# A change to a kernel

A Trainium2 kernel in Tile for eight cores. Each change is traced through the code before it is run; then its result is given, and at the end why.

## The inputs

From the reference program:

~~~python
kernel_name = 'mk_vit_tower_d1_tok_img1024_r4_1e1252'
~~~

The reference program's inputs, by name, type and shape, before any split over the cores:

~~~text
x: bfloat16 [8, 3, 256, 256]
L0_tok_scharr: bfloat16 [2, 1, 3, 3]
L0_attn_norm1_w: bfloat16 [256]
L0_attn_norm1_b: bfloat16 [256]
L0_attn_norm2_w: bfloat16 [256]
L0_attn_norm2_b: bfloat16 [256]
L0_attn_wq: bfloat16 [256, 256]
L0_attn_wk: bfloat16 [256, 256]
L0_attn_wv: bfloat16 [256, 256]
L0_attn_wo: bfloat16 [256, 256]
L0_attn_w1: bfloat16 [1024, 256]
L0_attn_b1: bfloat16 [1024]
L0_attn_w2: bfloat16 [256, 1024]
L0_attn_b2: bfloat16 [256]
L0_attn_ls1: bfloat16 [256]
L0_attn_ls2: bfloat16 [256]
L0_ffn_gate_w: bfloat16 [16, 256]
L0_ffn_w1: bfloat16 [16, 128, 256]
L0_ffn_w3: bfloat16 [16, 128, 256]
L0_ffn_w2: bfloat16 [16, 256, 128]
L0_ffn_sw1: bfloat16 [128, 256]
L0_ffn_sw3: bfloat16 [128, 256]
L0_ffn_sw2: bfloat16 [256, 128]
~~~

## The kernel

This version passes the check below.

~~~python
import numpy as np
from concourse import bass, mybir
F32 = mybir.dt.float32
F32R = mybir.dt.float32r
BF16 = mybir.dt.bfloat16
ALU = mybir.AluOpType
ACTF = mybir.ActivationFunctionType
AX = mybir.AxisListType
NEG = -1.0e30
EPS = 1e-5
GRAY = (0.2989, 0.587, 0.114)
def input_shard_spec():
    e8 = ("core_a", "core_b", "hbm")
    return {
        "x": (e8, None, None, None),
        "L0_attn_w1": (e8, None),
        "L0_attn_w2": (None, e8),
        "L0_ffn_w1": (e8, None, None),
        "L0_ffn_w3": (e8, None, None),
        "L0_ffn_w2": (e8, None, None),
    }
def _bf16(a):
    import ml_dtypes
    return np.ascontiguousarray(a).astype(ml_dtypes.bfloat16)
def _consts():
    p = np.arange(128)
    dst = p[:, None] - p[None, :]
    c = np.where((dst >= 0) & (dst < 125), 0.0, NEG)
    w = np.where(p[None, :] >= p[:, None] + 4, 0.0, NEG)
    inv = 1.0 / 10000.0 ** (np.arange(0, 16, 2, dtype=np.float32) / 16)
    fr = np.arange(256, dtype=np.float32)[:, None] * inv[None, :]
    emb = np.concatenate([fr, fr], axis=1)
    cos, sin = np.cos(emb), np.sin(emb)
    sgn = np.concatenate([-np.ones(8), np.ones(8)])
    cosT = np.tile(cos.T, (8, 1))
    sinT = np.tile((sin * sgn[None, :]).T, (8, 1))
    late = np.concatenate([w, c, w.T, c.T, cosT, sinT], axis=1)
    f = np.zeros((128, 26), np.float32)
    f[:, 0] = (p // 16) % 2 == 0
    f[:, 1] = (p // 16) % 2 == 1
    f[:, 2] = p % 32 == 16
    f[:, 3] = p % 32 == 0
    f[:, 4] = -0.5
    for dj in range(3):
        for ch in range(3):
            f[dj * 3 + ch, 8 + dj:26:3] = 0.5 * GRAY[ch]
            f[dj * 3 + ch, 6] = dj != 0
            f[dj * 3 + ch, 7] = dj != 2
    sel = np.kron(np.eye(8), np.ones((1, 128)))
    gs = []
    for g in GRAY:
        hi = float(_bf16(np.float32([g]))[0])
        gs += [hi, float(_bf16(np.float32([np.float32(g) - np.float32(hi)]))[0])]
    return _bf16(late), f, _bf16(sel), gs
class _InOrder:
    def __init__(self, tc, eng):
        self._tc, self._eng = tc, eng
    def __getattr__(self, name):
        f = getattr(self._eng, name)
        def call(*a, **k):
            r = f(*a, **k)
            return self._tc.keep_in_program_order(r)
        return call
def kernel(tc, ins, outs):
    nc = tc.nc
    ins = {k: v[tuple(slice(None) for _ in v.shape)] for k, v in ins.items()}
    out = outs[0][:, :, :]
    V, S, G, T = (_InOrder(tc, e) for e in (nc.vector, nc.scalar, nc.gpsimd, nc.tensor))
    GF = nc.gpsimd
    cl, cf, csel, gs = _consts()
    d_cl = nc.inline_tensor(cl, name="const_late")
    d_cf = nc.inline_tensor(cf, name="const_f")
    d_sel = nc.inline_tensor(csel, name="const_sel")
    x = ins["x"]
    grp = [list(range(8))]
    with (
        tc.sbuf_pool(name="sb", bufs=1) as sb,
        tc.sbuf_pool(name="rot", bufs=4) as rot,
        tc.psum_pool(name="ps", bufs=8) as psp,
        tc.tile_pool(name="dr", bufs=1, space=bass.MemoryType.DRAM) as drp,
    ):
        def st(name, shape, dt=BF16):
            return sb.tile(shape, dt, name=name)
        def bank(dt=F32):
            return psp.tile([128, 512 if dt in (F32, F32R) else 1024], dt, name="b", tag="b")
        xs = st("xs", [128, 3, 2, 256])
        xv = x.rearrange("b c (i p) w -> (b c) p i w", p=128)
        sch = ins["L0_tok_scharr"]
        scb = st("scb", [128, 18])
        xh = st("xh", [9, 2, 256])
        cF = st("cF", [128, 26], F32)
        cG = st("cG", [128, 6, 128])
        SP = _InOrder(tc, nc.sync)
        S.dma_start(out=scb[:], in_=bass.AP(sch.tensor, sch.offset, [[0, 128], [1, 18]]))
        S.preload_act_table(ACTF.Exp)
        SP.dma_start(out=xs[:, 0], in_=xv[0])
        SP.dma_start(out=xs[:, 1], in_=xv[1])
        SP.dma_start(out=xs[:, 2], in_=xv[2])
        SP.dma_start(out=cF[:], in_=d_cf[:, :])
        SP.dma_start(out=xh[:].rearrange("p r w -> p (r w)"),
                     in_=bass.AP(x.tensor, x.offset + 127 * 256 - 1, [[1, 3], [65536, 3], [1, 512]]))
        wq = st("wqn", [128, 4, 2, 256])
        def load_w(n):
            SP.dma_start(out=wq[:, n], in_=ins["L0_attn_" + ("wq", "wk", "wv", "wo")[n]].rearrange("(a p) d -> p a d", p=128))
        load_w(0)
        load_w(1)
        vec = st("vec", [8, 128])
        vec2 = st("vec2", [4, 128])
        vrow = {}
        def load_v(names):
            for n in names:
                r = len(vrow)
                vrow[n] = 2 * r
                t = vec[2 * r:2 * r + 2] if r < 4 else vec2[2 * r - 8:2 * r - 6]
                SP.dma_start(out=t, in_=ins["L0_attn_" + n].rearrange("(a p) -> a p", p=128))
        load_v(("norm1_w", "norm1_b", "ls1", "ls2"))
        load_w(2)
        sw = st("sw", [128, 3, 256])
        SP.dma_start(out=sw[:, 0], in_=ins["L0_ffn_sw1"][:, :])
        SP.dma_start(out=sw[:, 1], in_=ins["L0_ffn_sw3"][:, :])
        SP.dma_start(out=sw[:, 2].rearrange("p (a h) -> p a h", a=2),
                     in_=ins["L0_ffn_sw2"].rearrange("(a p) h -> p a h", p=128))
        gw = st("gw", [16, 256])
        SP.dma_start(out=gw[:], in_=ins["L0_ffn_gate_w"][:, :])
        mw = st("mw", [128, 2, 3, 256])
        SP.dma_start(out=mw[:, :, 0], in_=ins["L0_ffn_w1"].rearrange("e h d -> h e d"))
        SP.dma_start(out=mw[:, :, 1], in_=ins["L0_ffn_w3"].rearrange("e h d -> h e d"))
        for e in range(2):
            SP.dma_start(out=mw[:, e, 2].rearrange("p (a h) -> p a h", a=2),
                         in_=ins["L0_ffn_w2"][e].rearrange("(a p) h -> p a h", p=128))
        cL = st("cL", [128, 512 + 512])
        SP.dma_start(out=cL[:], in_=d_cl[:, :])
        fw1 = st("fw1", [128, 256])
        SP.dma_start(out=fw1[:], in_=ins["L0_attn_w1"][:, :])
        fw2 = st("fw2", [128, 2, 128])
        SP.dma_start(out=fw2[:], in_=ins["L0_attn_w2"].rearrange("(a p) f -> p a f", p=128))
        load_w(3)
        load_v(("norm2_w", "norm2_b"))
        zz = st("zz", [128, 256])
        sm4 = st("sm4", [128, 4, 128])
        gr = st("gr", [128, 2, 258], F32R)
        hb = st("hb", [9, 2, 2, 128], F32R)
        Mz = st("Mz", [128, 2, 2, 288])
        va = st("va", [128, 2, 16, 17])
        ones = st("ones", [1, 128])
        V.memset(zz[:], 0.0)
        V.memset(sm4[:], 0.0)
        V.memset(gr[:, :, 0:1].bitcast(F32), 0.0)
        V.memset(gr[:, :, 257:258].bitcast(F32), 0.0)
        V.memset(hb[:].bitcast(F32), 0.0)
        V.memset(va[:, :, :, 16:17], 1.0)
        V.memset(ones[:], 1.0)
        for k, off, val in ((0, 0, 1.0), (1, 1, 0.5), (2, 0, 0.5), (3, -1, 0.5)):
            G.affine_select(sm4[:, k], sm4[:, k], [[1, 128]], ALU.not_equal, val, base=-off, channel_multiplier=-1)
        ident = sm4[:, 0]
        b1r = st("b1r", [128, 128])
        brow = st("brow", [1, 2, 256])
        sel = st("sel", [128, 1024])
        xhm = st("xhm", [9, 2, 256], F32R)
        scf = st("scf", [128, 18], F32)
        for n in range(6):
            V.tensor_scalar(cG[:, n], ident, gs[n], None, ALU.mult)
        V.tensor_copy(scf[:], scb[:])
        bm = st("bm", [128, 6, 128], F32R)
        def spin(n):
            w_ = bank()
            for _ in range(n):
                T.matmul(w_[:, 0:256], zz[:, 0:128], zz[:], start=True, stop=True)
        def spinb(n, w_):
            for _ in range(n):
                T.matmul(w_[:, 0:256], zz[:, 0:128], zz[:], start=True, stop=True)
        spin(12)
        pgr = [bank(), bank()]
        for n in range(6):
            for i in range(2):
                T.matmul(pgr[i][:, 0:256], cG[:, n], xs[:, n // 2, i], start=n == 0, stop=n == 5)
        tmps = [st("bt%d" % q, [128, 128]) for q in range(6)]
        sc = lambda q, di: scf[:, (q // 3) * 9 + di * 3 + q % 3:(q // 3) * 9 + di * 3 + q % 3 + 1]
        for q in range(6):
            S.activation(tmps[q][:], sm4[:, 1], ACTF.Copy, scale=sc(q, 0))
        for i in range(2):
            S.copy(gr[:, i, 1:257], pgr[i][:, 0:256])
        def band(q, di):
            V.scalar_tensor_tensor(bm[:, q] if di == 2 else tmps[q][:], sm4[:, di + 1], sc(q, di), tmps[q][:], ALU.mult, ALU.add)
        hs = st("hs", [9, 18], F32)
        band(0, 1)
        band(1, 1)
        band(0, 2)
        band(2, 1)
        band(1, 2)
        V.tensor_tensor(hs[:], scb[0:9, :], cF[0:9, 8:26], ALU.mult)
        band(2, 2)
        with nc.allow_low_precision(reason="sums with one nonzero term"):
            for side, di, col in ((0, 2, 127), (1, 0, 0)):
                V.tensor_reduce(hb[:, side, :, col], hs[:].rearrange("p (o i j) -> p o i j", o=2, i=3)[:, :, di],
                                AX.X, ALU.add)
        for q in (3, 4):
            band(q, 1)
        for q in (3, 4):
            band(q, 2)
        V.memset(Mz[:], 0.0)
        tg = [st("tg%d" % k, [128, 128]) for k in range(2)]
        for k in range(2):
            G.tensor_scalar(tg[k][:], sm4[:, k + 2], sc(5, k + 1), None, ALU.mult)
        G.tensor_tensor(tg[0][:], tg[0][:], tg[1][:], ALU.add)
        G.tensor_tensor(bm[:, 5], tg[0][:], tmps[5][:], ALU.add)
        G.tensor_copy(xhm[:], xh[:])
        G.tensor_scalar(xhm[:, :, 0:1], xh[:, :, 0:1], cF[0:9, 6:7], None, ALU.mult)
        G.tensor_scalar(xhm[:, :, 255:256], xh[:, :, 255:256], cF[0:9, 7:8], None, ALU.mult)
        G.memset(b1r[:], 0.0)
        G.memset(sel[:], 0.0)
        G.dma_start(out=b1r[0:8], in_=ins["L0_attn_b1"].rearrange("(a p) -> a p", p=128))
        G.dma_start(out=brow[:, 0], in_=ins["L0_attn_b2"].rearrange("(a d) -> a d", a=1))
        G.dma_start(out=brow[:, 1], in_=ins["L0_attn_ls2"].rearrange("(a d) -> a d", a=1))
        G.dma_start(out=sel[0:8], in_=d_sel[:, :])
        eb = [bank() for _ in range(2)]
        ecol = lambda i, o: eb[i][:, o * 256:o * 256 + 256]
        wT = st("wT", [128, 4, 2, 256])
        wR = st("wR", [128, 2, 2, 256])
        def wtrans(n0, ns=2):
            wp = bank(BF16)
            for n in range(ns):
                for k in range(2):
                    for a in range(2):
                        T.transpose(wp[:, n * 512 + k * 256 + a * 128:n * 512 + k * 256 + a * 128 + 128],
                                    wq[:, n0 + n, a, k * 128:k * 128 + 128], ident)
            return wp
        def convmm(q, i):
            T.matmul(ecol(i, q // 3), bm[:, q], gr[:, i, q % 3:q % 3 + 256], start=q == 0, stop=True, skip_group_check=True)
        wqk = wtrans(0)
        S.copy(wT[:, 0:2].rearrange("p n k e -> p (n k e)"), wqk[:])
        identr = st("identr", [128, 128], F32R)
        V.tensor_copy(identr[:], ident)
        for q in range(3):
            for i in range(2):
                convmm(q, i)
        for i in range(2):
            for o in range(2):
                T.matmul(ecol(i, o), hb[:, i, o], xhm[:, 1 - i], start=False, stop=True, skip_group_check=True)
            for q in range(3, 6):
                convmm(q, i)
        wpv = wtrans(2, 1)
        h = st("h", [128, 2, 256], F32)
        ab = st("ab", [128, 2, 2, 256], F32)
        xin = st("xin", [128, 2, 256], F32R)
        xn = st("xn", [128, 2, 256])
        for i, o in ((0, 0), (0, 1), (1, 0), (1, 1)):
            S.activation(ab[:, i, o], ecol(i, o), ACTF.Abs)
        def bn(src, name):
            b = st("bn" + name, [128, 6], F32)
            V.bn_stats(b[:], src)
            return b
        def aggr(b, name):
            mv = st("mv" + name, [128, 2], F32)
            V.bn_aggr(mv[:], b[:])
            return mv
        def rpow(eng, dst, src, n):
            eng.tensor_tensor(dst, src, cF[:, 4:5].to_broadcast([128, n]), ALU.pow)
        def rstd(b, name):
            return rstd2(aggr(b, name), name)
        def rstd2(mv, name):
            ve = st("ve" + name, [128, 1], F32)
            r_ = st("r" + name, [128, 1], F32)
            V.tensor_scalar(ve[:], mv[:, 1:2], EPS, None, ALU.add)
            rpow(GF, r_[:], ve[:], 1)
            return mv, r_
        rr, mvs, ves = [], [], []
        def outer(i):
            mv = aggr(bns[i], "o%d" % i)
            ve = st("veo%d" % i, [128, 2], F32)
            r_ = st("rro%d" % i, [128, 2], F32)
            V.tensor_scalar(ve[:, 1:2], mv[:, 1:2], 1.0 + EPS, EPS * EPS, ALU.mult, ALU.add)
            V.tensor_scalar(ve[:, 0:1], mv[:, 1:2], EPS, None, ALU.add)
            rpow(G, r_[:, 1:2], ve[:, 1:2], 1)
            mvs.append(mv)
            ves.append(ve)
            rr.append(r_)
        V.tensor_tensor(h[:, 0], ab[:, 0, 0], ab[:, 0, 1], ALU.add)
        bns = [bn(h[:, 0], "0")]
        V.tensor_tensor(h[:, 1], ab[:, 1, 0], ab[:, 1, 1], ALU.add)
        outer(0)
        bns.append(bn(h[:, 1], "1"))
        outer(1)
        for i in range(2):
            rpow(G, rr[i][:, 0:1], ves[i][:, 0:1], 1)
        for i in range(2):
            G.tensor_scalar(xin[:, i], h[:, i], mvs[i][:, 0:1], rr[i][:, 0:1], ALU.subtract, ALU.mult)
        vecT = st("vecT", [128, 12], F32)
        def vtrans(src, r0, n):
            vp = bank(BF16)
            T.transpose(vp[:, 0:n], src[:], ident[0:n, 0:n])
            S.copy(vecT[:, r0:r0 + n], vp[:, 0:n])
        vtrans(vec, 0, 8)
        vc = lambda k, j: vecT[:, vrow[k] + j:vrow[k] + j + 1]
        def xnorm(i):
            V.tensor_scalar(xn[:, i], h[:, i], mvs[i][:, 0:1], rr[i][:, 1:2], ALU.subtract, ALU.mult)
        src = wqk[:].rearrange("p (h two e) -> p h two e", two=2, e=8)
        dst = wR[:].rearrange("p n k (h two e) -> p (n k h) two e", two=2, e=8)
        S.copy(dst[:, :, 0], src[:, :, 1])
        S.copy(dst[:, :, 1], src[:, :, 0])
        S.copy(wT[:, 2].rearrange("p k e -> p (k e)"), wpv[:, 0:512])
        swT = st("swT", [128, 768])
        gwT = st("gwT", [128, 2, 16], F32R)
        spin(5)
        sp = bank(BF16)
        for m in range(3):
            for dk in range(2):
                T.transpose(sp[:, m * 256 + dk * 128:m * 256 + dk * 128 + 128],
                            sw[:, m, dk * 128:dk * 128 + 128], ident)
        for dk in range(2):
            T.transpose(sp[:, 768 + dk * 16:768 + dk * 16 + 16], gw[:, dk * 128:dk * 128 + 128], ident[0:16, 0:16])
        S.copy(swT[:], sp[:, 0:768])
        ml = st("ml", [128, 2, 768])
        def mtrans(e):
            mp = bank(BF16)
            for m in range(3):
                for dk in range(2):
                    T.transpose(mp[:, m * 256 + dk * 128:m * 256 + dk * 128 + 128],
                                mw[:, e, m, dk * 128:dk * 128 + 128], ident)
            return mp
        mp0 = mtrans(0)
        S.copy(ml[:, 0], mp0[:, 0:768])
        mp1 = mtrans(1)
        xnorm(0)
        mWC = cL[:, 0:256]
        mC = cL[:, 128:256]
        mWCt = cL[:, 256:512]
        mCt = cL[:, 384:512]
        h1 = st("h1", [128, 2, 256])
        q0 = st("q0", [128, 2, 2, 256])
        kt = st("kt", [128, 2, 2, 256])
        tsl = [slice(0, 128), slice(128, 256)]
        def tr2(src, idm=None, dt=BF16):
            p = bank(dt)
            for dk in range(2):
                T.transpose(p[:, dk * 128:dk * 128 + 128], src[:, dk * 128:dk * 128 + 128], ident if idm is None else idm)
            return p
        def affine_v(p, dst, i, wk, bk):
            for dk in range(2):
                V.tensor_scalar(dst[:, dk, tsl[i]], p[:, dk * 128:dk * 128 + 128], vc(wk, dk), vc(bk, dk), ALU.mult, ALU.add)
        def qkmm(i):
            pb = [bank(), bank()]
            for u, wsrc in enumerate((wT, wR)):
                for n in range(2):
                    for et in range(2):
                        for dk in range(2):
                            c = (n * 2 + et) * 128
                            T.matmul(pb[u][:, c:c + 128], wsrc[:, n, dk, et * 128:et * 128 + 128], h1[:, dk, tsl[i]],
                                     start=dk == 0, stop=dk == 1)
            return pb
        def rope(i, pb):
            b3 = [128, 4, 128]
            ta = rot.tile(b3, BF16, name="ropa", tag="ropa")
            tb = rot.tile(b3, BF16, name="ropb", tag="ropb")
            qk = rot.tile(b3, BF16, name="qk", tag="qk")
            v4 = lambda t: t[:].rearrange("p (a t) -> p a t", a=4)
            V.tensor_tensor(ta[:], v4(pb[0]), cL[:, 512:768][:, tsl[i]].unsqueeze(1).to_broadcast(b3), ALU.mult)
            V.tensor_tensor(tb[:], v4(pb[1]), cL[:, 768:1024][:, tsl[i]].unsqueeze(1).to_broadcast(b3), ALU.mult)
            V.tensor_tensor(qk[:], ta[:], tb[:], ALU.add)
            for par in range(2):
                V.tensor_scalar(q0[:, :, par, tsl[i]], qk[:, 0:2], cF[:, par:par + 1], None, ALU.mult)
            for par in range(2):
                S.activation(kt[:, :, par, tsl[i]], qk[:, 2:4], ACTF.Identity, bias=cF[:, 2 + par:3 + par],
                             scale=cF[:, par:par + 1])
        def vmm(i, pv):
            for dk in range(2):
                T.matmul(pv[:, i * 256:i * 256 + 256], h1[:, dk, tsl[i]], wT[:, 2, dk], start=i == 0 and dk == 0, stop=True,
                         skip_group_check=True)
        def vcopy(i, pv):
            S.copy(va[:, i, :, 0:16], pv[:, i * 256:i * 256 + 256].rearrange("p (h e) -> p h e", e=16))
        p0 = tr2(xn[:, 0])
        affine_v(p0, h1, 0, "norm1_w", "norm1_b")
        xnorm(1)
        p1_ = tr2(xn[:, 1])
        pb0 = qkmm(0)
        for dk in range(2):
            S.activation(h1[:, dk, tsl[1]], p1_[:, dk * 128:dk * 128 + 128], ACTF.Identity, bias=vc("norm1_b", dk),
                         scale=vc("norm1_w", dk))
        S.copy(gwT[:].rearrange("p k e -> p (k e)"), sp[:, 768:800])
        S.copy(ml[:, 1], mp1[:, 0:768])
        for a in range(2):
            V.tensor_scalar(fw2[:, a], fw2[:, a], vc("ls2", a), None, ALU.mult)
        fl = st("fl", [128, 512])
        fp = bank(BF16)
        for dk in range(2):
            T.transpose(fp[:, dk * 128:dk * 128 + 128], fw1[:, dk * 128:dk * 128 + 128], ident)
            T.transpose(fp[:, 256 + dk * 128:256 + dk * 128 + 128], fw2[:, dk], ident)
        pb1 = qkmm(1)
        S.copy(fl[:], fp[:, 0:512])
        for a in range(2):
            V.tensor_scalar(wq[:, 3, a], wq[:, 3, a], vc("ls1", a), None, ALU.mult)
        rope(0, pb0)
        fall = st("fall", [128, 8, 512])
        mall = st("mall", [128, 8, 1536])
        b2l = st("b2l", [1, 256])
        GF.tensor_tensor(b2l[:], brow[:, 0], brow[:, 1], ALU.mult)
        at = st("at", [128, 2, 256])
        qm = st("qm", [128, 2, 2, 256])
        def mm1(o_, l, r_, first=False):
            T.matmul(o_, l, r_, start=first, stop=True, skip_group_check=True)
        def mview(i):
            return Mz[:, i, :, 16:272].rearrange("p e (a j r) -> p e j a r", a=2, j=4)[:, :, :, :, 0]
        def masks(bk, i, m):
            for j in range(len(bk)):
                w_ = m.shape[1]
                mm1(bk[j][:].rearrange("p (h s) -> p h s", s=w_), ident, m.unsqueeze(1).to_broadcast([128, 512 // w_, w_]))
        def pass1(i, ets, sb_, js=range(4)):
            ts = slice(i * 128, i * 128 + 128)
            nb = i + 1
            n = 0
            for et in ets:
                for par in range(2):
                    for j in js:
                        rows = slice(32 * j, 32 * j + 32)
                        mm1(sb_[j][:, n:n + 128 * nb], q0[rows, et, par, ts], kt[rows, et, par, 0:128 * nb], n == 0)
                    n += 128 * nb
            masks([sb_[j] for j in js], i, mWC if i else mC)
            return sb_
        def rowmax(i, ets, sb_, js):
            for j in js:
                o_ = mview(i)[:, :, j] if i == 0 else mview(i)[:, ets[0], j]
                src = sb_[j][:].rearrange("p (h s) -> p h s", s=128 * (i + 1))
                if i == 0:
                    src = src.rearrange("p (e a) s -> p e a s", e=2)
                V.tensor_reduce(o_, src, AX.X, ALU.max, negate=True)
        def shiftq(i, ets, mb, full=False):
            sl = [(et, par) for et in ets for par in range(2)]
            if full:
                for n, (et, par) in enumerate(sl):
                    mm1(mb[:, n * 128:n * 128 + 128], ident, q0[:, et, par, tsl[i]], n == 0)
            for n, (et, par) in enumerate(sl):
                mm1(mb[:, n * 128:n * 128 + 128], Mz[:, i, et, par * 144:par * 144 + 128], ident, n == 0 and not full)
        def addq(i, ets, mb, full=False):
            e0, e1 = ets[0], ets[-1] + 1
            d, m_ = qm[:, e0:e1, :, tsl[i]], mb[:, 0:256 * len(ets)].rearrange("p (e a t) -> p e a t", a=2, t=128)
            if full:
                S.copy(d, m_)
            else:
                V.tensor_tensor(d, m_, q0[:, e0:e1, :, tsl[i]], ALU.add)
        def scoreT(i, ets, qb, js=range(4)):
            ts = slice(i * 128, i * 128 + 128)
            n = 0
            for et in ets:
                for par in range(2):
                    for blk in range(i + 1):
                        for j in js:
                            rows = slice(32 * j, 32 * j + 32)
                            mm1(qb[j][:, n:n + 128], kt[rows, et, par, blk * 128:blk * 128 + 128], qm[rows, et, par, ts], n == 0)
                        n += 128
        pt = {k: st("pt%d%d" % k, [128, 4, 512]) for k in ((0, 0), (1, 0), (1, 1))}
        def expT(i, ets, qb, j):
            masks([qb[j]], i, mWCt if i else mCt)
            expo(i, ets, qb, j)
        def expo(i, ets, qb, j):
            S.activation(pt[i, ets[0]][:, j], qb[j][:], ACTF.Exp, scale=0.25)
        def pvmm(i, ets, po):
            nb = i + 1
            p_ = pt[i, ets[0]]
            for n, et in enumerate(ets):
                for j in range(4):
                    for par in range(2):
                        hd = n * 8 + j * 2 + par
                        for blk in range(nb):
                            c = ((n * 2 + par) * nb + blk) * 128
                            T.matmul(po[:, hd * 17:hd * 17 + 17], p_[:, j, c:c + 128], va[:, blk, et * 8 + j * 2 + par],
                                     start=blk == 0, stop=blk == nb - 1)
        def anorm(i, ets, po):
            nh = 8 * len(ets)
            pr = po[:, 0:nh * 17].rearrange("p (h e) -> p h e", e=17)
            rc = rot.tile([128, 16, 1], F32, name="rc", tag="rc")
            V.reciprocal(rc[:, 0:nh], pr[:, :, 16:17])
            yield
            e0 = ets[0] * 128
            V.tensor_tensor(at[:, i, e0:e0 + nh * 16].rearrange("p (h e) -> p h e", e=16), pr[:, :, 0:16],
                            rc[:, 0:nh].to_broadcast([128, nh, 16]), ALU.mult)
            yield
        aT = st("aT", [128, 2, 256])
        hx = st("hx", [128, 2, 256], F32R)
        xn2 = st("xn2", [128, 2, 256])
        h2 = st("h2", [128, 2, 256])
        gf = st("gf", [128, 2, 1024])
        hp = st("hp", [128, 2, 256], F32)
        def wo_tr(i, k, p):
            T.transpose(p[:, k * 64:k * 64 + 64].bitcast(BF16), at[:, i, k * 128:k * 128 + 128], ident)
        def wo_cp(i, p):
            (S.copy if i else V.tensor_copy)(aT[:, :, tsl[i]], p[:, 0:128].bitcast(BF16).rearrange("p (k t) -> p k t", k=2))
        def wo_mm(i, pw):
            for k in range(2):
                T.matmul(pw[:, 0:256], aT[:, k, tsl[i]], wT[:, 3, k], start=False, stop=k == 1)
        def wo_in(i, pw):
            T.matmul(pw[:, 0:256], identr[:], xin[:, i], start=True, stop=False)
        def resid(i, pw):
            b_ = bn(pw[:, 0:256], "2%d" % i)
            yield
            mv = aggr(b_, "2%d" % i)
            yield
            yield rstd2(mv, "2%d" % i)
        def hsum(i, pw):
            V.tensor_tensor(hx[:, i], pw[:, 0:256], h[:, i], ALU.add)
        def xnorm2(i, pw, mr):
            V.tensor_scalar(xn2[:, i], pw[:, 0:256], mr[0][:, 0:1], mr[1][:], ALU.subtract, ALU.mult)
        def ffn_bias(pf):
            for half in range(2):
                T.matmul(pf[half][:], b1r[:], sel[:, half * 512:half * 512 + 512], start=True, stop=True, skip_group_check=True)
        def tr2n(i, p):
            for dk in range(2):
                T.transpose(p[:, dk * 64:dk * 64 + 64].bitcast(BF16), xn2[:, i, dk * 128:dk * 128 + 128], ident)
            return p[:, 0:128].bitcast(BF16)
        def ffn_up(i, pf):
            for half in range(2):
                for z in range(4):
                    r = half * 4 + z
                    for dk in range(2):
                        mm1(pf[half][:, z * 128:z * 128 + 128], fall[:, r, dk * 128:dk * 128 + 128], h2[:, dk, tsl[i]])
        def gelu(i, pf):
            for half in range(2):
                S.activation(gf[:, i, half * 512:half * 512 + 512], pf[half][:], ACTF.Gelu)
        def ffn_down(i, half, pf2):
            if half == 0:
                T.matmul(pf2[:, 0:256], identr[:], hx[:, i], start=True, stop=False)
                T.matmul(pf2[:, 0:256], ones[:], b2l[:], start=False, stop=False)
            for r in range(4 * half, 4 * half + 4):
                T.matmul(pf2[:, 0:256], gf[:, i, r * 128:r * 128 + 128], fall[:, r, 256:512], start=False, stop=r == 7)
        xT = st("xT", [128, 2, 256])
        xTr = st("xTr", [128, 2, 256], F32R)
        cbs = st("cbs", [128, 2, 2048])
        PIECES = ((0, 0, 256), (1, 0, 256))
        res = [st("res%d" % k, [128, c1 - c0]) for k, (i, c0, c1) in enumerate(PIECES)]
        def ln3a(i, pf2):
            return rstd(bn(pf2[:, 0:256], "3%d" % i), "3%d" % i)
        def hcopy(i, pf2):
            S.copy(hp[:, i], pf2[:, 0:256])
        def xnorm3(i, pf2, mr):
            mv, r_ = mr
            xf = rot.tile([128, 256], F32R, name="xf", tag="xf")
            V.tensor_scalar(xf[:], pf2[:, 0:256], mv[:, 0:1], r_[:], ALU.subtract, ALU.mult)
            return xf
        def xtr(i, xf, p):
            for dk in range(2):
                T.transpose(p[:, dk * 128:dk * 128 + 128].bitcast(F32R), xf[:, dk * 128:dk * 128 + 128], identr[:])
            V.tensor_copy(xT[:, :, tsl[i]], p[:, 0:256].rearrange("p (k t) -> p k t", k=2))
        def xtr_r(i, p):
            S.copy(xTr[:, :, tsl[i]], p[:, 0:256].rearrange("p (k t) -> p k t", k=2))
        def gmm(i, pg):
            for dk in range(2):
                mm1(pg[:, i * 16:i * 16 + 16], xTr[:, dk, tsl[i]], gwT[:, dk], i == 0 and dk == 0)
        def gate(i, pg):
            f16 = lambda n, dt=F32, w=16: st(n + str(i), [128, w], dt)
            v8, lx, th, dn, ex, sm, cb = f16("v8", w=8), f16("lx"), f16("th"), f16("dn"), f16("ex"), f16("sm", w=1), f16("cb", BF16)
            L = pg[:, i * 16:i * 16 + 16]
            V.max(v8[:], L)
            yield cb
            V.tensor_scalar(lx[:], L, v8[:, 0:1], None, ALU.subtract)
            S.activation(th[:], lx[:], ACTF.Tanh, scale=0.5)
            yield cb
            V.tensor_scalar(dn[:], th[:], -1.0, 1.0, ALU.mult, ALU.add)
            yield cb
            V.reciprocal(dn[:], dn[:])
            yield cb
            V.scalar_tensor_tensor(ex[:], th[:], 1.0, dn[:], ALU.add, ALU.mult)
            yield cb
            V.scalar_tensor_tensor(ex[:], L, v8[:, 3:4], ex[:], ALU.is_ge, ALU.mult, accum_out=sm[:])
            yield cb
            V.reciprocal(sm[:], sm[:])
            yield cb
            V.tensor_scalar(cb[:], ex[:], sm[:], None, ALU.mult)
            yield cb
        def wexp(q):
            return [swT[:]] if q < 0 else [mall[:, 2 * q + z // 2, (z % 2) * 768:(z % 2) * 768 + 768] for z in range(4)]
        def up_begin(i, q, nb):
            if q < 0:
                b_ = nb()
                return [b_[:, 0:128], b_[:, 128:256]]
            return [nb()[:], nb()[:]]
        def up_half(i, q, ph, u):
            for z, w_ in enumerate(wexp(q)):
                for dk in range(2):
                    mm1(ph[u][:, z * 128:z * 128 + 128], w_[:, u * 256 + dk * 128:u * 256 + dk * 128 + 128],
                        xT[:, dk, tsl[i]], z == 0 and dk == 0 and (q >= 0 or u == 0))
        def silu(i, q, ph):
            n = 128 if q < 0 else 512
            si = rot.tile([128, 512], BF16, name="si", tag="si")
            S.activation(si[:, 0:n], ph[0], ACTF.Silu)
            return si
        def act(i, q):
            n = 128 if q < 0 else 512
            return st("ac%d_%d" % (i, q + 1), [128, n])
        def glu(i, q, ph, si):
            ac = act(i, q)
            V.tensor_tensor(ac[:], ph[1], si[:, 0:128 if q < 0 else 512], ALU.mult)
            return ac
        dcb = [drp.tile([16, 128], BF16, name="dcb%d" % i) for i in range(2)]
        scb_ = [st("cbT%d" % i, [16, 128]) for i in range(2)]
        def spread(i, cb, p):
            pv = p[0:16, 256 + i * 64:256 + i * 64 + 64].bitcast(BF16)
            T.transpose(pv, cb[:], ident)
            S.copy(scb_[i][:], pv)
            SP.dma_start(out=dcb[i][:], in_=scb_[i][:])
            for hf in range(2):
                src = dcb[i][8 * hf:8 * hf + 8, :]
                SP.dma_start(out=cbs[:, i, hf * 1024:hf * 1024 + 1024],
                             in_=src.rearrange("e t -> (e t)").unsqueeze(0).to_broadcast([128, 1024]))
        def weigh(i, q, ac):
            V.tensor_tensor(ac[:], ac[:], cbs[:, i, q * 512:q * 512 + 512], ALU.mult)
        def down(i, q, ac, acc, first=False, c0=0, c1=256):
            for z, w_ in enumerate(wexp(q)):
                mm1(acc[:, i * 256 + c0:i * 256 + c1], ac[:, z * 128:z * 128 + 128], w_[:, 512 + c0:512 + c1], first and z == 0)
        def finish(i, acc, res, c0=0, c1=256):
            V.tensor_tensor(res[:], acc[:, i * 256 + c0:i * 256 + c1], hp[:, i, c0:c1], ALU.add)
        both = (0, 1)
        pv = bank()
        vmm(0, pv)
        vmm(1, pv)
        wpo = wtrans(3, 1)
        sb0 = [bank() for _ in range(4)]
        vtrans(vec2, 8, 4)
        vcopy(0, pv)
        vcopy(1, pv)
        S.copy(wT[:, 3].rearrange("p k e -> p (k e)"), wpo[:, 0:512])
        pass1(0, both, sb0)
        rope(1, pb1)
        with tc.collective(replica_groups=grp, shared_outs=[fall[:], mall[:]], sems=2) as cc:
            s0, s1 = cc.sems
            i0 = cc.remote_dma_broadcast_einops(fall[:], fl[:], remote_sem=s0, repeat="R p f -> S p R f")
            i1 = cc.remote_dma_broadcast_einops(mall[:], ml[:].rearrange("p e f -> p (e f)"), remote_sem=s1,
                                                repeat="R p f -> S p R f")
            cc.wait_inc(s0, i0, acquire=[fall[:]])
            cc.wait_inc(s1, i1, acquire=[mall[:]])
        R = [bank() for _ in range(8)]
        B = [R[0], R[3], R[6], R[7], R[4], R[2], R[1], R[5]]
        e0, e1 = (0,), (1,)
        sb10 = [B[0], B[6], B[5], B[1]]
        qb0 = [B[4], B[7], B[2], B[3]]
        rowmax(0, both, sb0, range(4))
        pass1(1, e0, sb10)
        shiftq(0, both, B[4], True)
        addq(0, both, B[4], True)
        rowmax(1, e0, sb10, range(4))
        scoreT(0, both, qb0)
        for j in range(4):
            expT(0, both, qb0, j)
        shiftq(1, e0, B[4])
        sb11 = sb10
        pass1(1, e1, sb11, (0, 1))
        addq(1, e0, B[4])
        rowmax(1, e1, sb11, (0, 1))
        pass1(1, e1, sb11, (2, 3))
        rowmax(1, e1, sb11, (2, 3))
        qb10 = [B[7], B[2], B[3], B[4]]
        scoreT(1, e0, qb10)
        for j in range(4):
            expT(1, e0, qb10, j)
        B = [B[5], B[0], B[1], B[6], B[4], B[2], B[7], B[3]]
        shiftq(1, e1, B[1])
        addq(1, e1, B[1])
        qb11 = [B[3], B[0], B[6], B[5]]
        pvmm(0, both, B[2])
        an0 = anorm(0, both, B[2])
        next(an0)
        next(an0)
        scoreT(1, e1, qb11)
        expT(1, e1, qb11, 0)
        expT(1, e1, qb11, 1)
        expT(1, e1, qb11, 2)
        wo_tr(0, 0, B[7])
        wo_tr(0, 1, B[7])
        wo_cp(0, B[7])
        expT(1, e1, qb11, 3)
        wo_in(0, B[4])
        wo_mm(0, B[4])
        pvmm(1, e0, B[1])
        an1 = anorm(1, e0, B[1])
        rs0 = resid(0, B[4])
        next(rs0)
        next(an1)
        next(rs0)
        next(an1)
        mr0 = next(rs0)
        hsum(0, B[4])
        pf0, pf1 = [B[3], B[0]], [B[6], B[5]]
        ffn_bias(pf0)
        pvmm(1, e1, B[2])
        wo_tr(1, 0, B[7])
        S.preload_act_table(ACTF.Gelu)
        wo_in(1, B[1])
        ffn_bias(pf1)
        an1 = anorm(1, e1, B[2])
        next(an1)
        next(an1)
        xnorm2(0, B[4], mr0)
        wo_tr(1, 1, B[7])
        wo_cp(1, B[7])
        pn0 = tr2n(0, B[4])
        wo_mm(1, B[1])
        affine_v(pn0, h2, 0, "norm2_w", "norm2_b")
        rs1 = resid(1, B[1])
        next(rs1)
        next(rs1)
        mr1 = next(rs1)
        ffn_up(0, pf0)
        gelu(0, pf0)
        hsum(1, B[1])
        ffn_down(0, 0, B[2])
        xnorm2(1, B[1], mr1)
        pn1 = tr2n(1, B[4])
        affine_v(pn1, h2, 1, "norm2_w", "norm2_b")
        ffn_down(0, 1, B[2])
        mg0 = ln3a(0, B[2])
        ffn_up(1, pf1)
        gelu(1, pf1)
        S.preload_act_table(ACTF.Silu)
        xf0 = xnorm3(0, B[2], mg0)
        ffn_down(1, 0, B[7])
        ffn_down(1, 1, B[7])
        xtr(0, xf0, B[1])
        xtr_r(0, B[1])
        acc, misc = B[2], B[4]
        ring = [B[3], B[0], B[5], B[6], B[1], B[7]]
        turn = iter(range(10 ** 6))
        nb = lambda: ring[next(turn) % len(ring)]
        A, U, Z = {}, {}, {}
        def go_up(i, q, mid=None):
            ph = U[i, q] = up_begin(i, q, nb)
            up_half(i, q, ph, 0)
            if mid:
                mid()
            up_half(i, q, ph, 1)
        def go_silu(i, q):
            Z[i, q] = silu(i, q, U[i, q])
        def go_glu(i, q):
            A[i, q] = glu(i, q, U[i, q], Z[i, q])
        mg1 = ln3a(1, B[7])
        go_up(0, -1)
        gmm(0, misc)
        g0 = gate(0, misc)
        next(g0)
        next(g0)
        go_silu(0, -1)
        xf1 = xnorm3(1, B[7], mg1)
        go_up(0, 0)
        go_silu(0, 0)
        hcopy(0, B[2])
        hcopy(1, B[7])
        go_glu(0, -1)
        next(g0)
        next(g0)
        go_up(0, 1)
        ptr = nb()
        xtr(1, xf1, ptr)
        xtr_r(1, ptr)
        go_silu(0, 1)
        for _ in range(4):
            cb0 = next(g0)
        go_glu(0, 0)
        go_up(0, 2)
        spread(0, cb0, acc)
        go_glu(0, 1)
        gmm(1, misc)
        go_silu(0, 2)
        g1 = gate(1, misc)
        next(g1)
        next(g1)
        go_glu(0, 2)
        go_up(0, 3)
        go_silu(0, 3)
        for _ in range(4):
            next(g1)
        go_up(1, -1)
        go_silu(1, -1)
        next(g1)
        cb1 = next(g1)
        go_glu(0, 3)
        go_up(1, 0)
        go_silu(1, 0)
        go_glu(1, -1)
        go_glu(1, 0)
        spread(1, cb1, acc)
        go_up(1, 1)
        go_silu(1, 1)
        go_up(1, 2)
        go_silu(1, 2)
        for q in range(4):
            weigh(0, q, A[0, q])
        go_glu(1, 1)
        go_glu(1, 2)
        for q in (-1, 0, 1, 2, 3):
            down(0, q, A[0, q], acc, q < 0)
        go_up(1, 3)
        go_silu(1, 3)
        finish(0, acc, res[0])
        for q in range(3):
            weigh(1, q, A[1, q])
        go_glu(1, 3)
        weigh(1, 3, A[1, 3])
        for q in (-1, 0, 1, 2, 3):
            down(1, q, A[1, q], acc)
        finish(1, acc, res[1])
        ev = [st("ev%d" % k, [128, 8, c1 - c0]) for k, (i, c0, c1) in enumerate(PIECES)]
        with tc.collective(replica_groups=grp, shared_outs=[e[:] for e in ev], sems=2) as cc:
            inc = [cc.remote_dma_broadcast_einops(ev[k][:], res[k][:], remote_sem=cc.sems[k], repeat="R p f -> S p R f")
                   for k in range(2)]
            for k in range(2):
                cc.wait_inc(cc.sems[k], inc[k], acquire=[ev[k][:]])
        ov = out.rearrange("b (i p) d -> p b i d", p=128)
        SP.dma_start(out=ov[:, 0:4, 0], in_=ev[0][:, 0:4])
        G.dma_start(out=ov[:, 4:8, 0], in_=ev[0][:, 4:8])
        SP.dma_start(out=ov[:, :, 1], in_=ev[1][:])
~~~

## The check

Each version is built for the chip and then run in the instruction-level simulator with its race detector on. The run must end, and the outputs must be finite and agree with the reference within bounds. A version can fail by a data race, a semaphore race, a deadlock, NaN or inf, wrong values, a read of memory that it has not written, or a refusal by the build. The simulator fills memory that was never written with NaN and refuses most reads of bytes that still belong to an earlier tile. Tile gives a tile its slot at its first write; tiles of one tag take their slots in the order in which the code first writes them, while other ready work may be reordered; a deadlock over slots is found when the kernel is built.

## Change 1, to the kernel above

~~~diff
--- before.py
+++ after.py
@@ -104,16 +104,18 @@
             SP.dma_start(out=wq[:, n], in_=ins["L0_attn_" + ("wq", "wk", "wv", "wo")[n]].rearrange("(a p) d -> p a d", p=128))
         load_w(0)
         load_w(1)
-        vec = st("vec", [8, 128])
-        vec2 = st("vec2", [4, 128])
+        vec = st("vec", [4, 128])
+        nrm = st("nrm", [128, 4, 256])
         vrow = {}
-        def load_v(names):
-            for n in names:
-                r = len(vrow)
-                vrow[n] = 2 * r
-                t = vec[2 * r:2 * r + 2] if r < 4 else vec2[2 * r - 8:2 * r - 6]
-                SP.dma_start(out=t, in_=ins["L0_attn_" + n].rearrange("(a p) -> a p", p=128))
-        load_v(("norm1_w", "norm1_b", "ls1", "ls2"))
+        def load_n(k, n):
+            a = ins["L0_attn_" + n]
+            SP.dma_start(out=nrm[:, k], in_=bass.AP(a.tensor, a.offset, [[0, 128], [1, 256]]))
+        load_n(0, "norm1_w")
+        load_n(1, "norm1_b")
+        for n in ("ls1", "ls2"):
+            r = len(vrow)
+            vrow[n] = 2 * r
+            SP.dma_start(out=vec[2 * r:2 * r + 2], in_=ins["L0_attn_" + n].rearrange("(a p) -> a p", p=128))
         load_w(2)
         sw = st("sw", [128, 3, 256])
         SP.dma_start(out=sw[:, 0], in_=ins["L0_ffn_sw1"][:, :])
@@ -122,20 +124,21 @@
                      in_=ins["L0_ffn_sw2"].rearrange("(a p) h -> p a h", p=128))
         gw = st("gw", [16, 256])
         SP.dma_start(out=gw[:], in_=ins["L0_ffn_gate_w"][:, :])
+        cL = st("cL", [128, 512 + 512])
+        SP.dma_start(out=cL[:], in_=d_cl[:, :])
         mw = st("mw", [128, 2, 3, 256])
         SP.dma_start(out=mw[:, :, 0], in_=ins["L0_ffn_w1"].rearrange("e h d -> h e d"))
         SP.dma_start(out=mw[:, :, 1], in_=ins["L0_ffn_w3"].rearrange("e h d -> h e d"))
         for e in range(2):
             SP.dma_start(out=mw[:, e, 2].rearrange("p (a h) -> p a h", a=2),
                          in_=ins["L0_ffn_w2"][e].rearrange("(a p) h -> p a h", p=128))
-        cL = st("cL", [128, 512 + 512])
-        SP.dma_start(out=cL[:], in_=d_cl[:, :])
         fw1 = st("fw1", [128, 256])
         SP.dma_start(out=fw1[:], in_=ins["L0_attn_w1"][:, :])
         fw2 = st("fw2", [128, 2, 128])
         SP.dma_start(out=fw2[:], in_=ins["L0_attn_w2"].rearrange("(a p) f -> p a f", p=128))
         load_w(3)
-        load_v(("norm2_w", "norm2_b"))
+        load_n(2, "norm2_w")
+        load_n(3, "norm2_b")
         zz = st("zz", [128, 256])
         sm4 = st("sm4", [128, 4, 128])
         gr = st("gr", [128, 2, 258], F32R)
@@ -209,12 +212,8 @@
         G.tensor_scalar(xhm[:, :, 255:256], xh[:, :, 255:256], cF[0:9, 7:8], None, ALU.mult)
         G.memset(b1r[:], 0.0)
         G.memset(sel[:], 0.0)
-        G.dma_start(out=b1r[0:8], in_=ins["L0_attn_b1"].rearrange("(a p) -> a p", p=128))
-        G.dma_start(out=brow[:, 0], in_=ins["L0_attn_b2"].rearrange("(a d) -> a d", a=1))
-        G.dma_start(out=brow[:, 1], in_=ins["L0_attn_ls2"].rearrange("(a d) -> a d", a=1))
-        G.dma_start(out=sel[0:8], in_=d_sel[:, :])
-        eb = [bank() for _ in range(2)]
-        ecol = lambda i, o: eb[i][:, o * 256:o * 256 + 256]
+        eb = [bank() for _ in range(4)]
+        ecol = lambda i, o: eb[2 * i + o][:, 0:256]
         wT = st("wT", [128, 4, 2, 256])
         wR = st("wR", [128, 2, 2, 256])
         def wtrans(n0, ns=2):
@@ -225,20 +224,18 @@
                         T.transpose(wp[:, n * 512 + k * 256 + a * 128:n * 512 + k * 256 + a * 128 + 128],
                                     wq[:, n0 + n, a, k * 128:k * 128 + 128], ident)
             return wp
-        def convmm(q, i):
-            T.matmul(ecol(i, q // 3), bm[:, q], gr[:, i, q % 3:q % 3 + 256], start=q == 0, stop=True, skip_group_check=True)
         wqk = wtrans(0)
         S.copy(wT[:, 0:2].rearrange("p n k e -> p (n k e)"), wqk[:])
         identr = st("identr", [128, 128], F32R)
         V.tensor_copy(identr[:], ident)
-        for q in range(3):
-            for i in range(2):
-                convmm(q, i)
         for i in range(2):
-            for o in range(2):
+            for q in (0, 1, 2, 5, 3, 4) if i == 0 else range(6):
+                if q == 3 and i:
+                    T.matmul(ecol(i, 0), hb[:, i, 0], xhm[:, 1 - i], start=False, stop=True, skip_group_check=True)
+                T.matmul(ecol(i, q // 3), bm[:, q], gr[:, i, q % 3:q % 3 + 256],
+                         start=q == (0, 5 if i == 0 else 3)[q // 3], stop=True, skip_group_check=True)
+            for o in range(i, 2):
                 T.matmul(ecol(i, o), hb[:, i, o], xhm[:, 1 - i], start=False, stop=True, skip_group_check=True)
-            for q in range(3, 6):
-                convmm(q, i)
         wpv = wtrans(2, 1)
         h = st("h", [128, 2, 256], F32)
         ab = st("ab", [128, 2, 2, 256], F32)
@@ -254,46 +251,60 @@
             mv = st("mv" + name, [128, 2], F32)
             V.bn_aggr(mv[:], b[:])
             return mv
-        def rpow(eng, dst, src, n):
-            eng.tensor_tensor(dst, src, cF[:, 4:5].to_broadcast([128, n]), ALU.pow)
+        def rpow(eng, dst, ve):
+            eng.tensor_tensor(dst, ve, cF[:, 4:5], ALU.pow)
         def rstd(b, name):
             return rstd2(aggr(b, name), name)
         def rstd2(mv, name):
             ve = st("ve" + name, [128, 1], F32)
             r_ = st("r" + name, [128, 1], F32)
             V.tensor_scalar(ve[:], mv[:, 1:2], EPS, None, ALU.add)
-            rpow(GF, r_[:], ve[:], 1)
+            rpow(GF, r_[:], ve[:])
             return mv, r_
-        rr, mvs, ves = [], [], []
+        rr, rs, mvs, xt = [], [], [], []
+        n4 = lambda k: nrm[:, k]
         def outer(i):
             mv = aggr(bns[i], "o%d" % i)
-            ve = st("veo%d" % i, [128, 2], F32)
-            r_ = st("rro%d" % i, [128, 2], F32)
-            V.tensor_scalar(ve[:, 1:2], mv[:, 1:2], 1.0 + EPS, EPS * EPS, ALU.mult, ALU.add)
-            V.tensor_scalar(ve[:, 0:1], mv[:, 1:2], EPS, None, ALU.add)
-            rpow(G, r_[:, 1:2], ve[:, 1:2], 1)
+            ve = st("veo%d" % i, [128, 1], F32)
+            rr.append(st("rro%d" % i, [128, 1], F32))
+            rs.append(st("rso%d" % i, [128, 1], F32))
+            V.tensor_scalar(ve[:], mv[:, 1:2], 1.0 + EPS, EPS * EPS, ALU.mult, ALU.add)
+            rpow(G, rr[i][:], ve[:])
             mvs.append(mv)
-            ves.append(ve)
-            rr.append(r_)
+        def weighed(i, src, mv, k, name):
+            t = rot.tile([128, 256], F32, name=name, tag="xt")
+            V.scalar_tensor_tensor(t[:], src, mv[:, 0:1], n4(k), ALU.subtract, ALU.mult)
+            return t
+        def xnorm(i):
+            V.scalar_tensor_tensor(xn[:, i], xt[i][:], rr[i][:], n4(1), ALU.mult, ALU.add)
         V.tensor_tensor(h[:, 0], ab[:, 0, 0], ab[:, 0, 1], ALU.add)
         bns = [bn(h[:, 0], "0")]
+        outer(0)
         V.tensor_tensor(h[:, 1], ab[:, 1, 0], ab[:, 1, 1], ALU.add)
-        outer(0)
+        xt.append(weighed(0, h[:, 0], mvs[0], 0, "xt0"))
+        xnorm(0)
         bns.append(bn(h[:, 1], "1"))
         outer(1)
+        xt.append(weighed(1, h[:, 1], mvs[1], 0, "xt1"))
         for i in range(2):
-            rpow(G, rr[i][:, 0:1], ves[i][:, 0:1], 1)
+            ve = st("veq%d" % i, [128, 1], F32)
+            V.tensor_scalar(ve[:], mvs[i][:, 1:2], EPS, None, ALU.add)
+            rpow(G, rs[i][:], ve[:])
+        G.dma_start(out=b1r[0:8], in_=ins["L0_attn_b1"].rearrange("(a p) -> a p", p=128))
+        G.dma_start(out=brow[:, 0], in_=ins["L0_attn_b2"].rearrange("(a d) -> a d", a=1))
+        G.dma_start(out=brow[:, 1], in_=ins["L0_attn_ls2"].rearrange("(a d) -> a d", a=1))
+        G.dma_start(out=sel[0:8], in_=d_sel[:, :])
         for i in range(2):
-            G.tensor_scalar(xin[:, i], h[:, i], mvs[i][:, 0:1], rr[i][:, 0:1], ALU.subtract, ALU.mult)
-        vecT = st("vecT", [128, 12], F32)
+            G.tensor_scalar(xin[:, i], h[:, i], mvs[i][:, 0:1], rs[i][:], ALU.subtract, ALU.mult)
+        b2l = st("b2l", [1, 256])
+        G.tensor_tensor(b2l[:], brow[:, 0], brow[:, 1], ALU.mult)
+        vecT = st("vecT", [128, 4], F32)
         def vtrans(src, r0, n):
             vp = bank(BF16)
             T.transpose(vp[:, 0:n], src[:], ident[0:n, 0:n])
             S.copy(vecT[:, r0:r0 + n], vp[:, 0:n])
-        vtrans(vec, 0, 8)
+        vtrans(vec, 0, 4)
         vc = lambda k, j: vecT[:, vrow[k] + j:vrow[k] + j + 1]
-        def xnorm(i):
-            V.tensor_scalar(xn[:, i], h[:, i], mvs[i][:, 0:1], rr[i][:, 1:2], ALU.subtract, ALU.mult)
         src = wqk[:].rearrange("p (h two e) -> p h two e", two=2, e=8)
         dst = wR[:].rearrange("p n k (h two e) -> p (n k h) two e", two=2, e=8)
         S.copy(dst[:, :, 0], src[:, :, 1])
@@ -318,10 +329,6 @@
                     T.transpose(mp[:, m * 256 + dk * 128:m * 256 + dk * 128 + 128],
                                 mw[:, e, m, dk * 128:dk * 128 + 128], ident)
             return mp
-        mp0 = mtrans(0)
-        S.copy(ml[:, 0], mp0[:, 0:768])
-        mp1 = mtrans(1)
-        xnorm(0)
         mWC = cL[:, 0:256]
         mC = cL[:, 128:256]
         mWCt = cL[:, 256:512]
@@ -335,9 +342,8 @@
             for dk in range(2):
                 T.transpose(p[:, dk * 128:dk * 128 + 128], src[:, dk * 128:dk * 128 + 128], ident if idm is None else idm)
             return p
-        def affine_v(p, dst, i, wk, bk):
-            for dk in range(2):
-                V.tensor_scalar(dst[:, dk, tsl[i]], p[:, dk * 128:dk * 128 + 128], vc(wk, dk), vc(bk, dk), ALU.mult, ALU.add)
+        def copy2(eng, p, dst, i):
+            eng(dst[:, :, tsl[i]], p[:, 0:256].rearrange("p (k t) -> p k t", k=2))
         def qkmm(i):
             pb = [bank(), bank()]
             for u, wsrc in enumerate((wT, wR)):
@@ -369,15 +375,14 @@
         def vcopy(i, pv):
             S.copy(va[:, i, :, 0:16], pv[:, i * 256:i * 256 + 256].rearrange("p (h e) -> p h e", e=16))
         p0 = tr2(xn[:, 0])
-        affine_v(p0, h1, 0, "norm1_w", "norm1_b")
+        copy2(V.tensor_copy, p0, h1, 0)
         xnorm(1)
+        pb0 = qkmm(0)
         p1_ = tr2(xn[:, 1])
-        pb0 = qkmm(0)
-        for dk in range(2):
-            S.activation(h1[:, dk, tsl[1]], p1_[:, dk * 128:dk * 128 + 128], ACTF.Identity, bias=vc("norm1_b", dk),
-                         scale=vc("norm1_w", dk))
+        mp0 = mtrans(0)
+        copy2(S.copy, p1_, h1, 1)
         S.copy(gwT[:].rearrange("p k e -> p (k e)"), sp[:, 768:800])
-        S.copy(ml[:, 1], mp1[:, 0:768])
+        S.copy(ml[:, 0], mp0[:, 0:768])
         for a in range(2):
             V.tensor_scalar(fw2[:, a], fw2[:, a], vc("ls2", a), None, ALU.mult)
         fl = st("fl", [128, 512])
@@ -386,14 +391,13 @@
             T.transpose(fp[:, dk * 128:dk * 128 + 128], fw1[:, dk * 128:dk * 128 + 128], ident)
             T.transpose(fp[:, 256 + dk * 128:256 + dk * 128 + 128], fw2[:, dk], ident)
         pb1 = qkmm(1)
+        mp1 = mtrans(1)
         S.copy(fl[:], fp[:, 0:512])
         for a in range(2):
             V.tensor_scalar(wq[:, 3, a], wq[:, 3, a], vc("ls1", a), None, ALU.mult)
         rope(0, pb0)
         fall = st("fall", [128, 8, 512])
         mall = st("mall", [128, 8, 1536])
-        b2l = st("b2l", [1, 256])
-        GF.tensor_tensor(b2l[:], brow[:, 0], brow[:, 1], ALU.mult)
         at = st("at", [128, 2, 256])
         qm = st("qm", [128, 2, 2, 256])
         def mm1(o_, l, r_, first=False):
@@ -497,8 +501,10 @@
             yield rstd2(mv, "2%d" % i)
         def hsum(i, pw):
             V.tensor_tensor(hx[:, i], pw[:, 0:256], h[:, i], ALU.add)
-        def xnorm2(i, pw, mr):
-            V.tensor_scalar(xn2[:, i], pw[:, 0:256], mr[0][:, 0:1], mr[1][:], ALU.subtract, ALU.mult)
+        def xw2(i, pw, mv):
+            return weighed(i, pw[:, 0:256], mv, 2, "xw%d" % i)
+        def xnorm2(i, t, mr):
+            V.scalar_tensor_tensor(xn2[:, i], t[:], mr[1][:], n4(3), ALU.mult, ALU.add)
         def ffn_bias(pf):
             for half in range(2):
                 T.matmul(pf[half][:], b1r[:], sel[:, half * 512:half * 512 + 512], start=True, stop=True, skip_group_check=True)
@@ -613,7 +619,6 @@
         vmm(1, pv)
         wpo = wtrans(3, 1)
         sb0 = [bank() for _ in range(4)]
-        vtrans(vec2, 8, 4)
         vcopy(0, pv)
         vcopy(1, pv)
         S.copy(wT[:, 3].rearrange("p k e -> p (k e)"), wpo[:, 0:512])
@@ -676,6 +681,7 @@
         next(rs0)
         next(an1)
         mr0 = next(rs0)
+        xw0 = xw2(0, B[4], mr0[0])
         hsum(0, B[4])
         pf0, pf1 = [B[3], B[0]], [B[6], B[5]]
         ffn_bias(pf0)
@@ -687,23 +693,24 @@
         an1 = anorm(1, e1, B[2])
         next(an1)
         next(an1)
-        xnorm2(0, B[4], mr0)
+        xnorm2(0, xw0, mr0)
         wo_tr(1, 1, B[7])
         wo_cp(1, B[7])
         pn0 = tr2n(0, B[4])
         wo_mm(1, B[1])
-        affine_v(pn0, h2, 0, "norm2_w", "norm2_b")
+        copy2(V.tensor_copy, pn0, h2, 0)
         rs1 = resid(1, B[1])
         next(rs1)
         next(rs1)
         mr1 = next(rs1)
+        xw1 = xw2(1, B[1], mr1[0])
         ffn_up(0, pf0)
         gelu(0, pf0)
         hsum(1, B[1])
         ffn_down(0, 0, B[2])
-        xnorm2(1, B[1], mr1)
+        xnorm2(1, xw1, mr1)
         pn1 = tr2n(1, B[4])
-        affine_v(pn1, h2, 1, "norm2_w", "norm2_b")
+        copy2(V.tensor_copy, pn1, h2, 1)
         ffn_down(0, 1, B[2])
         mg0 = ln3a(0, B[2])
         ffn_up(1, pf1)
~~~

### Trace

1. The hunks, in order.
- Loads: `vec` shrinks to [4,128], `vec2` goes, `nrm` [128,4,256] BF16 arrives; `load_n` broadcasts norm rows; the `cL` load moves ahead of `mw`.
- The four G DMAs (`b1r`, `brow` twice, `sel`) move later; `eb` grows from 2 banks to 4 and `ecol` gets its own bank per (i, o).
- The convolution loop is reordered, with a new start flag per bank.
- `rpow`, `outer`, `xnorm` are rewritten; `weighed`, `rs`, `xt`, tag `xt` in `rot` are new; `b2l` moves to G; `vecT` becomes 4 wide.
- `mp0 = mtrans(0)`, `S.copy(ml[:, 0], ...)`, `mp1 = mtrans(1)` and the early `xnorm(0)` are removed from before `mWC`.
- `affine_v` becomes `copy2`; `qkmm(0)`, `p1_` and `mtrans(0)` are reordered; the `ml` copy line changes.
- `mp1 = mtrans(1)` is added after `qkmm(1)`; the old `b2l` lines go.
- `xw2`/`xnorm2` are rewritten, `vtrans(vec2, 8, 4)` goes, and the tail calls follow.

2. Do all `vc` uses still have their column? `vrow` now holds ls1 = 0 and ls2 = 2. `vtrans(vec, 0, 4)` transposes [4,128] with `ident[0:4, 0:4]` into 4 columns of `vecT`. The remaining uses are `vc("ls2", a)` and `vc("ls1", a)`, columns 2, 3 and 0, 1. Norm weights no longer pass through `vc`, since `affine_v` has no calls left and the `S.activation` on `p1_` has become a `copy2`.

3. Is `nrm` complete before use? `load_n` runs for k = 0, 1, 2, 3, each writing 256 columns on 128 partitions with step 0 over the source, and a source may repeat. `n4(0)`, `n4(1)` serve `xnorm`; `n4(2)`, `n4(3)` serve `xnorm2`. Every row has a writer.

4. Convolution flags. For i = 0 the q order is 0, 1, 2, 5, 3, 4. Bank eb[0] gets start at q = 0, then 1, 2. Bank eb[1] gets start at q = 5, then 3, 4; then `hb` for o = 0 and 1 adds with `start=False`. For i = 1: q = 0 starts eb[2], q = 1, 2 add, at q = 3 the `hb` o = 0 term adds to eb[2], then q = 3 starts eb[3], 4 and 5 add, and `for o in range(1, 2)` adds the last edge. Each of the four sums has three taps plus one edge, and one start per bank, so no start clears another open group: the PSUM page's rule that `first_mm` clears a whole bank's bits is respected.

5. Statistics. `outer(0)` needs `bns[0]`, written one line before. `weighed(0, ...)` computes (h − mean)·w, `xnorm` multiplies by `rr` and adds b: the same value as the former normalise and affine. `rr` takes var·(1+EPS)+EPS² as before; `rs` takes var+EPS, which `xin` uses as before. The list `rs` does not clash with the later names `rs0`, `rs1`. `weighed` from PSUM in `xw2` has one PSUM tensor input; its scalar `mv` and `n4(2)` are in SBUF. `xt0`, `xt1`, `xw0`, `xw1` are four tiles on a tag with `bufs=4`, so none reuses a slot.

6. `xw0` reads B[4] before `pn0 = tr2n(0, B[4])` overwrites part of it, and `hsum(0, B[4])` also precedes. `xw1` reads B[1] before `xtr(0, xf0, B[1])`. These are tracked accesses of one tile and are ordered by it.

7. G order: the DMAs into `b1r` and `sel` follow their memsets, and `brow` is loaded before `G.tensor_tensor(b2l[:], ...)`. The first consumers, `ffn_bias` and `ffn_down`, come much later.

8. Slots of tag `b`, eight in all. First writes: spin, pgr 2, wqk, eb 4. That is exactly eight; then wpv takes the slot of spin, which has no later reader. vp, spin and sp take slots of pgr and eb, freed by the gr copies and the four Abs. wqk is freed by the `wR` copies, which need no later PE work. Next sp, p0, pb0 (2), p1_, mp0 are six, fp and one pb1 bank make eight; the second pb1 bank takes the slot of p0 (freed by a V copy), and mp1 one of p1_, sp or mp0, freed by S copies that come before `S.copy(fl...)`. Then pv, wpo, sb0 (4) beside pb1 (2) make eight, once `rope(0, pb0)` and the fl copy have run, neither of which waits for those tiles. No cycle shows.

9. Who reads mp1? The removed lines include `S.copy(ml[:, 1], mp1[:, 0:768])`. In its place stands `S.copy(ml[:, 0], mp0[:, 0:768])`. After the new `mp1 = mtrans(1)` come `S.copy(fl[:], fp[:, 0:512])`, the `wq` scaling and `rope(0, pb0)`. The kernel had only two writers of `ml`, one per expert; the plus lines restore only the one for e = 0.

10. Is the missing half read? `ml` is [128, 2, 768] BF16 in the `sb` pool, untouched by any memset. The collective issues `cc.remote_dma_broadcast_einops(mall[:], ml[:].rearrange("p e f -> p (e f)"), ...)`, all 1536 columns. Columns 768 to 1535, 1536 bytes per partition on 128 partitions, have no writer under any name. The tile does have a slot, since `ml[:, 0]` is written, so nothing in the printed lines makes the build stop there.

11. Could the bytes be harmless? `mall[:, r, 768:1536]` holds the second expert of each core, and `wexp(q)` takes it for z odd: `(z % 2) * 768` in `up_half` and `down`. Every second expert would be multiplied with filler NaN; a zero gate cannot hide it, because NaN times zero is NaN.

12. Weighing. The other hunks close: convolution starts, statistics, slot order and G order show no fault. The lost copy of mp1 into `ml[:, 1]` is certain on every schedule and on every core. It is met first at the broadcast of `ml`, as a read of bytes never written; NaN in the expert matmuls and outputs is the consequence, so E is the nearest alternative label. The forecast is a failure by reading unwritten memory.

Verdict before the run: it reads memory that it has not written, or goes out of bounds (chance of passing: 3 in 100).

### Result

The version read memory that it had not written, or went out of bounds.

~~~text
concourse.bass_interp.WorkerFailure: Worker process crashed during simulation: 3 (exit code 1), 4 (exit code 1)
Worker 3 raised RuntimeError: Attempt to read data for sbuf tensor ml_364 (id: 67) accessed memory that's partially uninitialized
(The other workers' errors are in this exception's `raised`, and on stderr.)
~~~

## Trying a fix

Steps 9 to 12 found this fault. Worker 3's message names `ml_364` as "partially uninitialized", which fits `ml[:, 1]`, columns 768 to 1535. The repair must restore `S.copy(ml[:, 1], mp1[:, 0:768])` after the moved `mp1 = mtrans(1)` and before the collective.

~~~diff
--- before.py
+++ after.py
@@ -394,4 +394,5 @@
         mp1 = mtrans(1)
         S.copy(fl[:], fp[:, 0:512])
+        S.copy(ml[:, 1], mp1[:, 0:768])
         for a in range(2):
             V.tensor_scalar(wq[:, 3, a], wq[:, 3, a], vc("ls1", a), None, ALU.mult)
~~~

Both halves of `ml` now have a writer ahead of the broadcast, so its 1536 columns are complete. The copy adds a reader that holds the bank of `mp1` longer, but it needs only transposes issued before `pv`, `wpo` and `sb0`, and precedes the ScalarE work of `rope(0, pb0)`; no slot cycle follows. What remains is a fault hidden behind the first, in the reordered convolution or the new normalisation, neither of which shows one on reading. Chance of passing: 90 in 100.

The patched version passed the check.

The run confirms that the added copy closes the fault and that the build finds no slot deadlock with it; the patched version was not run on a chip. The patch cures the fault and gives up nothing of change 1. Another place after `mp1 = mtrans(1)` and before the collective would fill the same bytes, if the build accepts the slot order with the bank of `mp1` held that long, as directly after `rope(0, pb0)`. The pass covers the other hunks only together.

## Why change 1 failed

The rule that decides the case is that a read such as this broadcast's may not touch bytes which were never written; it comes from the check's description. Before change 1, two copies, one per local expert, filled `ml` ahead of the broadcast. A chip would be harmed too (not run): by the code, every core would receive leftover SBUF bytes as the weights of each second expert.

The trace in hindsight. The forecast was right, by the real cause. Step 9 decided it, by listing the writers of `ml` before and after the change, and step 10 followed the missing half to the broadcast; both hold. Step 11's NaN in the experts was not seen, since the read was refused first. The printed error covers worker 3, with worker 4 also crashed, so "on every core" in step 12 rests on the code. The patched version keeps the convolution order, statistics and moved G DMAs of steps 4 to 7, and the bank order of step 8 with one more reader of `mp1`, and the simulator raised nothing against them; its pass says nothing of a chip.

To carry over. When a change moves, reorders or removes writes of a tile that is filled in parts, list the writers of each part before and after, and match them with the range that each later read, such as a broadcast, takes.
